# A change to a kernel

A Trainium2 kernel in Tile for eight cores. Each change is traced through the code before it is run; then its result is given, and at the end why.

## The reference

~~~python
import numpy as np
import jax
import jax.numpy as jnp
def _softmax(x, axis=-1):
    return jax.nn.softmax(x, axis=axis)
def _gelu(x):
    return jax.nn.gelu(x, approximate=True)
def _silu(x):
    return jax.nn.silu(x)
def _sigmoid(x):
    return jax.nn.sigmoid(x)
def _layernorm(x, axis=-1, eps=1e-5):
    m = jnp.mean(x, axis=axis, keepdims=True)
    v = jnp.var(x, axis=axis, keepdims=True)
    return (x - m) / jnp.sqrt(v + eps)
def _scatter_add(tgt, idx, src, axis=0):
    return tgt.at[idx].add(src)
def _segment_sum(src, seg, n):
    return jax.ops.segment_sum(src, seg, n)
kernel_name = 'mk_adj_resnorm_d2_adj_64_948a06'
def setup_float32(seed: int = 0):
    np.random.seed(seed)
    _w = jnp.asarray
    def _rec_inputs():
        import jax
        import jax.numpy as jnp
        _gk = jax.random.key(0)
        x = -0.006082 + 1.001 * jax.random.normal(jax.random.fold_in(_gk, 1), (128, 128, 64), jnp.float32)
        _w = (1.0 + jnp.arange(128, dtype=jnp.float32)) ** -0.5
        _w = _w / _w.mean()
        _pij = jnp.clip(0.0625 * _w[:, None] * _w[None, :], 0.0, 1.0)
        _a = jax.random.uniform(jax.random.fold_in(_gk, 2), (128, 128, 128)) < _pij
        _a = jnp.logical_or(_a, jnp.swapaxes(_a, -1, -2))
        _a = jnp.logical_or(_a, jnp.eye(128, dtype=bool))
        _af = _a.astype(jnp.float32)
        _af = _af * jax.random.uniform(jax.random.fold_in(_gk, 3), (128, 128, 128), jnp.float32, 0.05, 4.42607)
        adj = _af
        return x, adj
    x, adj = _rec_inputs()
    def _L0_gnn_setup():
        import jax, jax.numpy as jnp
        import numpy as np
        key = jax.random.key(0)
        ks = jax.random.split(key, 6)
        B, N, F, H, O = (2, 512, 64, 192, 64)
        x = jax.random.normal(ks[0], (B, N, F), dtype=jnp.float32)
        adj = jax.random.normal(ks[1], (B, N, N), dtype=jnp.float32)
        W1 = jax.random.normal(ks[2], (2 * F, H), dtype=jnp.float32) * (1.0 / np.sqrt(2 * F))
        b1 = jax.random.normal(ks[3], (H,), dtype=jnp.float32) * 0.02
        W2 = jax.random.normal(ks[4], (H, O), dtype=jnp.float32) * (1.0 / np.sqrt(H))
        b2 = jax.random.normal(ks[5], (O,), dtype=jnp.float32) * 0.02
        return {'x': x, 'adj': adj, 'W1': W1, 'b1': b1, 'W2': W2, 'b2': b2}
    _L0_gnn_all = _L0_gnn_setup()
    _L0_gnn_in = {k: v for k, v in _L0_gnn_all.items() if k in ('W1', 'b1', 'W2', 'b2', )}
    del _L0_gnn_all
    def _L1_gnn_setup():
        import jax, jax.numpy as jnp
        import numpy as np
        B, N, H = (4, 4096, 64)
        key = jax.random.key(0)
        ks = jax.random.split(key, 12)
        s = 1.0 / np.sqrt(H)
        h = jax.random.normal(ks[0], (B, N, H), dtype=jnp.float32)
        A = jax.random.uniform(ks[1], (B, N, N), dtype=jnp.float32)
        W1 = jax.random.normal(ks[2], (H, H), dtype=jnp.float32) * s
        b1 = jnp.zeros((H,), dtype=jnp.float32)
        W2 = jax.random.normal(ks[3], (H, H), dtype=jnp.float32) * s
        b2 = jnp.zeros((H,), dtype=jnp.float32)
        W_ih = jax.random.normal(ks[4], (3 * H, H), dtype=jnp.float32) * s
        b_ih = jnp.zeros((3 * H,), dtype=jnp.float32)
        W_hh = jax.random.normal(ks[5], (3 * H, H), dtype=jnp.float32) * s
        b_hh = jnp.zeros((3 * H,), dtype=jnp.float32)
        return {'h': h, 'A': A, 'W1': W1, 'b1': b1, 'W2': W2, 'b2': b2, 'W_ih': W_ih, 'b_ih': b_ih, 'W_hh': W_hh, 'b_hh': b_hh}
    _L1_gnn_all = _L1_gnn_setup()
    _L1_gnn_in = {k: v for k, v in _L1_gnn_all.items() if k in ('W1', 'b1', 'W2', 'b2', 'W_ih', 'b_ih', 'W_hh', 'b_hh', )}
    del _L1_gnn_all
    return {
        "x": x,
        "adj": adj,
        "L0_gnn_W1": _L0_gnn_in["W1"],
        "L0_gnn_b1": _L0_gnn_in["b1"],
        "L0_gnn_W2": _L0_gnn_in["W2"],
        "L0_gnn_b2": _L0_gnn_in["b2"],
        "L1_gnn_W1": _L1_gnn_in["W1"],
        "L1_gnn_b1": _L1_gnn_in["b1"],
        "L1_gnn_W2": _L1_gnn_in["W2"],
        "L1_gnn_b2": _L1_gnn_in["b2"],
        "L1_gnn_W_ih": _L1_gnn_in["W_ih"],
        "L1_gnn_b_ih": _L1_gnn_in["b_ih"],
        "L1_gnn_W_hh": _L1_gnn_in["W_hh"],
        "L1_gnn_b_hh": _L1_gnn_in["b_hh"],
    }
def reference_float32(x, adj, L0_gnn_W1, L0_gnn_b1, L0_gnn_W2, L0_gnn_b2, L1_gnn_W1, L1_gnn_b1, L1_gnn_W2, L1_gnn_b2, L1_gnn_W_ih, L1_gnn_b_ih, L1_gnn_W_hh, L1_gnn_b_hh):
    import jax
    import jax.numpy as jnp
    def _L0_gnn_ref(x, adj, W1, b1, W2, b2):
        import jax, jax.numpy as jnp
        import numpy as np
        F = x.shape[-1]
        mask = (adj > 0.0).astype(x.dtype)
        W1a, W1b = (W1[:F], W1[F:])
        xj_proj = x @ W1a
        diff = x[:, :, None, :] - x[:, None, :, :]
        h = jax.nn.relu(xj_proj[:, :, None, :] + diff @ W1b + b1)
        hm = jnp.einsum('bjkh,bjk->bjh', h, mask)
        deg = jnp.sum(mask, axis=-1)
        return hm @ W2 + deg[..., None] * b2
    def _L1_gnn_ref(h, A, W1, b1, W2, b2, W_ih, b_ih, W_hh, b_hh):
        import jax, jax.numpy as jnp
        import numpy as np
        B, N, H = (4, 4096, 64)
        m = jax.nn.relu(jnp.einsum('bnh,hk->bnk', h, W1) + b1)
        m = jax.nn.relu(jnp.einsum('bnh,hk->bnk', m, W2) + b2)
        msg = jax.nn.relu(jnp.einsum('bij,bjh->bih', A, m))
        gi = jnp.einsum('bnh,gh->bng', msg, W_ih) + b_ih
        gh = jnp.einsum('bnh,gh->bng', h, W_hh) + b_hh
        i_r, i_z, i_n = jnp.split(gi, 3, axis=-1)
        h_r, h_z, h_n = jnp.split(gh, 3, axis=-1)
        r = jax.nn.sigmoid(i_r + h_r)
        z = jax.nn.sigmoid(i_z + h_z)
        n = jnp.tanh(i_n + r * h_n)
        return (1.0 - z) * n + z * h
    x = _layernorm(x + _L0_gnn_ref(x, adj, L0_gnn_W1, L0_gnn_b1, L0_gnn_W2, L0_gnn_b2), axis=-1)
    x = _layernorm(x + _L1_gnn_ref(x, adj, L1_gnn_W1, L1_gnn_b1, L1_gnn_W2, L1_gnn_b2, L1_gnn_W_ih, L1_gnn_b_ih, L1_gnn_W_hh, L1_gnn_b_hh), axis=-1)
    return x
_drawn_inputs = setup_float32
def setup_float32(seed=0):
    import zlib
    import numpy as np
    out = dict(_drawn_inputs(seed))
    spreads = {'L1_gnn_b1': (0.0, 0.1),
     'L1_gnn_b2': (0.0, 0.1),
     'L1_gnn_b_ih': (0.0, 0.8),
     'L1_gnn_b_hh': (0.0, 0.8)}
    factors = {'L0_gnn_b1': 3.024}
    for name, (base, spread) in spreads.items():
        noise = np.random.default_rng([zlib.crc32(name.encode()), seed]).standard_normal(out[name].shape)
        drawn = base * np.exp(spread * noise) if base else spread * noise
        out[name] = jnp.asarray(drawn.astype(out[name].dtype))
    for name, factor in factors.items():
        out[name] = (out[name] * factor).astype(out[name].dtype)
    return out
def setup_inputs():
    return {k: jnp.asarray(v).astype(jnp.bfloat16) for k, v in setup_float32(0).items()}
def reference(**inputs):
    out = reference_float32(**{k: v.astype(jnp.float32) for k, v in inputs.items()})
    return jax.tree.map(lambda v: v.astype(jnp.bfloat16), out)
~~~

## The kernel

This version passes the check below.

~~~python
import concourse.bass as bass
from concourse import mybir
from concourse.masks import make_identity
from contextlib import ExitStack
from types import SimpleNamespace
F32 = mybir.dt.float32
BF = mybir.dt.bfloat16
ALU = mybir.AluOpType
ACTF = mybir.ActivationFunctionType
NB = 16
SIZES = (2, 4, 4, 4, 2)
STARTS = (0, 2, 6, 10, 14)
NG = len(SIZES)
GM = max(SIZES)
LSIZES = (4, 4, 4, 3, 1)
LSTARTS = (0, 4, 8, 12, 15)
NL = len(LSIZES)
PG = {STARTS[g] + q: (g, q) for g in range(NG) for q in range(SIZES[g])}
H = 192
S1N = 16
S2N = 8
V2 = 96
LIMIT = V2
MAGIC = 12582912.0
UO = (0, 2, 4, 1, 3, 5)
OFF = 255.0
MAXP = ((0, 0), (0, 1), (1, 0), (1, 1), (2, 0))
ORDER0 = tuple(("p", i, a) for i in range(4) for a in range(2)) + (("o", 0), ("o", 1), ("o", 2))
ORDER = (("p", 0, 0), ("p", 2, 1), ("p", 0, 1), ("o", 0), ("p", 1, 0), ("o", 1), ("p", 1, 1), ("o", 2), ("p", 2, 0), ("p", 3, 0), ("p", 3, 1))
def input_shard_spec():
    s = ("core_a", "core_b", "hbm")
    return {"x": (s, None, None), "adj": (s, None, None)}
def kernel(tc, ins, outs):
    nc = tc.nc
    x, adj, out = ins["x"], ins["adj"], outs[0]
    SUB, MUL, ADD, MAX = ALU.subtract, ALU.mult, ALU.add, ALU.max
    es0 = ExitStack()
    es = ExitStack()
    fin = es0.enter_context(tc.tile_pool(name="fin", bufs=1))
    pool = lambda name, bufs, **kw: es.enter_context(tc.tile_pool(name=name, bufs=bufs, **kw))
    cst = es0.enter_context(tc.tile_pool(name="cst", bufs=1))
    dram = es0.enter_context(tc.tile_pool(name="dram", bufs=1, space=bass.MemoryType.DRAM))
    E = SimpleNamespace()
    E.psD = pool("psD", 4, space=bass.MemoryType.PSUM)
    E.psH = pool("psH", 1, space=bass.MemoryType.PSUM)
    E.psM = pool("psM", 3, space=bass.MemoryType.PSUM)
    E.pq = pool("pq", 9)
    E.pxp = pool("pxp", 8)
    E.rp = pool("rp", 30)
    E.oh = pool("oh", 2)
    E.grp = pool("grp", 2)
    E.grl = pool("grl", 4)
    E.sm = pool("sm", 4)
    es.enter_context(tc.manual_schedule(engines={mybir.EngineType.PE, mybir.EngineType.Activation, mybir.EngineType.DVE, mybir.EngineType.Pool}))
    adjn = cst.tile([128, NB, 128], BF, name="adjn")
    xn = cst.tile([128, NB, 65], BF, name="xn")
    wt = cst.tile([65, 2, H], BF, name="wt")
    g0 = SIZES[0]
    warm = cst.tile([128, 1], F32, name="warm")
    nc.vector.memset(warm[:], 0.0)
    nc.vector.memset(xn[:, :, 64:65], 1.0)
    nc.sync.dma_start(out=adjn[:, 0:g0, :], in_=adj[0:g0].rearrange("b j k -> j b k"))
    nc.sync.dma_start(out=xn[:, 0:g0, 0:64], in_=x[0:g0].rearrange("b n f -> n b f"))
    nc.sync.dma_start(out=wt[0:64], in_=ins["L0_gnn_W1"].rearrange("(t f) h -> f t h", t=2))
    nc.vector.memset(wt[64:65, 1, :], 0.0)
    nc.sync.dma_start(out=wt[64:65, 0, :], in_=ins["L0_gnn_b1"][None, :])
    nc.scalar.activation(out=warm[:], in_=warm[:], func=ACTF.Sigmoid)
    for a, e in ((2, 6), (6, NB)):
        nc.sync.dma_start(out=adjn[:, a:e, :], in_=adj[a:e].rearrange("b j k -> j b k"))
        nc.sync.dma_start(out=xn[:, a:e, 0:64], in_=x[a:e].rearrange("b n f -> n b f"))
    ident = cst.tile([128, 128], BF, name="ident")
    make_identity(nc, ident[:])
    uinc = cst.tile([128, 128], BF, name="uinc")
    nc.gpsimd.memset(uinc[:], 1.0)
    nc.gpsimd.affine_select(out=uinc[:], in_=uinc[:], pattern=[[1, 128]], compare_op=ALU.is_ge, fill=0.0, base=0, channel_multiplier=-1)
    iov = cst.tile([128, V2], F32, name="iov")
    nc.gpsimd.iota(iov[:], pattern=[[1, V2]], base=0, channel_multiplier=0, allow_small_or_imprecise_dtypes=True)
    ustr = cst.tile([128, 128], BF, name="ustr")
    nc.vector.tensor_tensor(out=ustr[:], in0=uinc[:], in1=ident[:], op=SUB)
    uoff = cst.tile([128, 128], BF, name="uoff")
    nc.vector.scalar_tensor_tensor(out=uoff[:], in0=ident[:], scalar=-OFF, in1=uinc[:], op0=MUL, op1=ADD)
    ones = cst.tile([128, 128], BF, name="ones")
    nc.vector.memset(ones[:], 1.0)
    offc = cst.tile([128, 1], F32, name="offc")
    nc.vector.memset(offc[:], OFF)
    w1 = cst.tile([65, 2, H], BF, name="w1")
    nident = cst.tile([128, 128], BF, name="nident")
    nc.gpsimd.tensor_scalar(out=nident[:], in0=ident[:], scalar1=-1.0, scalar2=0.0, op0=MUL, op1=ADD)
    e1 = cst.tile([128, 4, 4, 32], BF, name="e1")
    for p in range(4):
        nc.gpsimd.tensor_copy(out=e1[:, p], in_=nident[:, 32 * p:32 * p + 32][:, None, :].broadcast_to([128, 4, 32]))
    w2 = cst.tile([128, 2, 64], BF, name="w2")
    b2bc = cst.tile([128, 64], BF, name="b2bc")
    g1 = cst.tile([65, 65], BF, name="g1")
    g2 = cst.tile([65, 64], BF, name="g2")
    wih = cst.tile([65, 192], BF, name="wih")
    whh = cst.tile([65, 192], BF, name="whh")
    stks = [cst.tile([65, GM, 128], BF, name=f"stk{i}") for i in range(2)]
    cofr = cst.tile([128, GM, V2], BF, name="cofr")
    b1n = cst.tile([128, 32], BF, name="b1n")
    b1p = cst.tile([128, 32], BF, name="b1p")
    b2s = cst.tile([128, 2, 32], BF, name="b2s")
    hsb = []
    for i in range(3):
        m = cst.tile([128, 2, 256], BF, name=f"hsb{i}")
        nc.gpsimd.memset(m[:, :, H:], 0.0)
        hsb.append(m)
    x1s = []
    for i in range(2):
        t = cst.tile([128, GM, 65], BF, name=f"x1_{i}")
        nc.vector.memset(t[:, :, 64:65], 1.0)
        x1s.append(t)
    b2z = cst.tile([128, 32], BF, name="b2z")
    nc.vector.memset(b2z[:], 0.0)
    stall = cst.tile([128, 3, NB], F32, name="stall")
    live, sparse = [0], [True]
    tasks = []
    def need():
        while live[0] >= 3:
            yield
    def ps(shape, dt, name):
        live[0] += 1
        return E.psM.tile(shape, dt, name=name, tag="m")
    def free():
        live[0] -= 1
    half = cst.tile([128, GM], F32, name="half")
    nc.vector.memset(half[:], -0.5)
    nc.vector.memset(cofr[:], 0.0)
    nc.gpsimd.tensor_scalar(out=cofr[0:1], in0=iov[0:1][:, None, :].broadcast_to([1, GM, V2]), scalar1=float(S2N), scalar2=float(S1N), op0=MUL, op1=ADD)
    def late_constants():
        for t in stks:
            nc.gpsimd.memset(t[64:65], 1.0)
        iv = lambda n: ident[:].rearrange("p (s v) -> p s v", v=n)
        f32_ = cst.tile([128, 2, 32], BF, name="f32_")
        nc.gpsimd.tensor_tensor(out=f32_[:], in0=iv(32)[:, 0:2], in1=iv(32)[:, 2:4], op=ADD)
        nc.gpsimd.tensor_tensor(out=b1p[:], in0=f32_[:, 0], in1=f32_[:, 1], op=ADD)
        nc.gpsimd.tensor_scalar(out=b1n[:], in0=b1p[:], scalar1=-1.0, scalar2=0.0, op0=MUL, op1=ADD)
        nc.gpsimd.memset(b2s[:], 0.0)
        for c in range(2):
            nc.gpsimd.tensor_tensor(out=b2s[:, c, 16 * c:16 * c + 16], in0=b1p[:, 0:16], in1=b1p[:, 16:32], op=ADD)
        nc.gpsimd.memset(w2[:], 0.0)
        nc.gpsimd.memset(g1[:], 0.0)
        nc.gpsimd.memset(g1[64:65, 64:65], 1.0)
        nc.sync.dma_start(out=w2[:, 0, :], in_=ins["L0_gnn_W2"][0:128, :])
        nc.sync.dma_start(out=w2[0:64, 1, :], in_=ins["L0_gnn_W2"][128:192, :])
        nc.sync.dma_start(out=b2bc[:], in_=ins["L0_gnn_b2"][None, :].broadcast_to([128, 64]))
        nc.sync.dma_start(out=g1[0:64, 0:64], in_=ins["L1_gnn_W1"][:, :])
        nc.sync.dma_start(out=g1[64:65, 0:64], in_=ins["L1_gnn_b1"][None, :])
        nc.sync.dma_start(out=g2[0:64], in_=ins["L1_gnn_W2"][:, :])
        nc.sync.dma_start(out=g2[64:65], in_=ins["L1_gnn_b2"][None, :])
        nc.sync.dma_start(out=wih[64:65, 0:64], in_=ins["L1_gnn_b_ih"][None, 128:192])
        nc.sync.dma_start(out=wih[64:65, 64:192], in_=ins["L1_gnn_b_ih"][None, 0:128])
        nc.sync.dma_start(out=whh[64:65, :], in_=ins["L1_gnn_b_hh"][None, :])
        wstk = cst.tile([96, 2, 128], BF, name="wstk")
        nc.sync.dma_start(out=wstk[:, :, 0:64], in_=ins["L1_gnn_W_ih"].rearrange("(t p) h -> p t h", t=2))
        nc.sync.dma_start(out=wstk[:, :, 64:128], in_=ins["L1_gnn_W_hh"].rearrange("(t p) h -> p t h", t=2))
        for _ in range(24):
            yield
        yield from need()
        pw = ps([128, 2, 96], BF, "pw")
        for t in range(2):
            nc.tensor.transpose(pw[:, t, :], wstk[:, t, :], ident[0:96, 0:96])
        yield
        yield
        pwf = pw[:].rearrange("p t g -> p (t g)")
        nc.scalar.copy(wih[0:64, 64:192], pwf[0:64, 0:128])
        nc.scalar.copy(wih[0:64, 0:64], pwf[0:64, 128:192])
        nc.scalar.copy(whh[0:64, :], pwf[64:128, :])
        free()
        yield
    scr = [dram.tile([32, 4, H], BF, name=f"scr{b}") for b in range(NB)]
    outacc = fin.tile([128, NB, 64], BF, name="outacc")
    every = fin.tile([128, 8, NB, 64], BF, name="every")
    S, RPN, AE, PX, HT, R = {}, {}, {}, {}, {}, {}
    AT, MT, S1, S2, AVT, NINV, MD = {}, {}, {}, {}, {}, {}, {}
    s1n, s2n = [0] * NG, [0] * NG
    flat = lambda t: t.rearrange("p a k -> p (a k)")
    def prep_p(g):
        G, b0 = SIZES[g], STARTS[g]
        yield from need()
        pt = ps([65, GM, 128], BF, "pt")
        for q in range(G):
            nc.tensor.transpose(pt[:, q, :], xn[:, b0 + q, :], ident[:])
        yield
        xt = E.grp.tile([65, GM, 128], BF, name="xtr")
        nc.scalar.copy(xt[:, 0:G], pt[:, 0:G])
        free()
        yield
        if g == 0:
            nc.vector.scalar_tensor_tensor(out=w1[:, 0, :], in0=wt[:, 0, :], scalar=-1.0, in1=wt[:, 1, :], op0=MUL, op1=SUB)
            nc.vector.tensor_scalar(out=w1[:, 1, :], in0=wt[:, 1, :], scalar1=-1.0, scalar2=None, op0=MUL)
        else:
            yield
        for q in range(G):
            b = b0 + q
            yield from need()
            pp = ps([128, 2, H], F32, "pp")
            nc.tensor.matmul(flat(pp[:]), xt[:, q, :], flat(w1[:]), start=True, stop=True)
            yield
            s = E.pq.tile([128, 2, H], BF, name="s")
            nc.scalar.copy(s[:], pp[:])
            free()
            S[b] = s
            if g > 0:
                nc.sync.dma_start(out=scr[b][:].rearrange("v p h -> p v h"), in_=s[:, 0, :])
                px = E.pxp.tile([128, 4, H], BF, name="px")
                nc.sync.dma_start(out=px[:], in_=scr[b][:].rearrange("v p h -> v (p h)")[None].broadcast_to([4, 32, 4 * H]))
                PX[b] = px
            yield
    def rpn(g):
        for q in range(SIZES[g]):
            b = STARTS[g] + q
            rp = E.pq.tile([128, H], BF, name="rp")
            nc.gpsimd.tensor_scalar(out=rp[:], in0=S[b][:, 0, :], scalar1=0.0, scalar2=NINV[g][:, q:q + 1], op0=ALU.min, op1=MUL)
            RPN[b] = rp
            yield
    def make_s1(g, r1):
        G = SIZES[g]
        s1 = E.oh.tile([128, GM * 4, S1N, 32], BF, name="s1")
        S1[g] = s1
        r1v = r1[:, 0:G].rearrange("p q (a v) -> p (q a) v", v=32)
        for s in range(S1N):
            nc.vector.tensor_scalar(out=s1[:, 0:G * 4, s, :], in0=r1v, scalar1=float(s + 1), scalar2=None, op0=ALU.is_equal)
            s1n[g] = s + 1
            if s % 2 == 1 or g > 1:
                yield
        if g > 0:
            md = E.grl.tile([128, GM, 128], BF, name="md")
            for a in range(2):
                thr = 4.0 * sum(m[1] == a for m in MAXP)
                nc.vector.tensor_scalar(out=md[:, 0:G, 64 * a:64 * a + 64], in0=r1[:, 0:G, 64 * a:64 * a + 64], scalar1=thr, scalar2=None, op0=ALU.is_le)
            MD[g] = md
        yield
    def make_s2(g, r2):
        G = SIZES[g]
        s2 = E.oh.tile([128, GM * 6, S2N, 16], BF, name="s2")
        S2[g] = s2
        r2v = r2[:, 0:G].rearrange("p q (t v) -> p (q t) v", v=16)
        pl = g >= 2
        for s in range(S2N):
            s2n[g] = s + 1
            (nc.gpsimd if pl else nc.vector).tensor_scalar(out=s2[:, 0:G * 6, s, :], in0=r2v, scalar1=float(s + 1), scalar2=None, op0=ALU.is_equal)
            if pl:
                yield
                yield
                if s % 2:
                    yield
            elif s % 2 == 1:
                yield
    def prep_a(g):
        G, b0 = SIZES[g], STARTS[g]
        yield from need()
        pa = ps([128, GM, 128], BF, "pa")
        for q in range(G):
            nc.tensor.transpose(pa[:, q, :], adjn[:, b0 + q, :], ident[:])
        yield
        at = E.grl.tile([128, GM, 128], BF, name="at")
        mt = E.grl.tile([128, GM, 128], BF, name="mt")
        if g == 0:
            nc.vector.tensor_scalar(out=mt[:, 0:G], in0=pa[:, 0:G], scalar1=0.0, scalar2=None, op0=ALU.is_gt)
        nc.scalar.copy(at[:, 0:G], pa[:, 0:G])
        free()
        yield
        if g > 0:
            nc.vector.tensor_scalar(out=mt[:, 0:G], in0=at[:, 0:G], scalar1=0.0, scalar2=None, op0=ALU.is_gt)
            yield
        yield from need()
        pr = ps([128, GM, 128], F32, "pr")
        nc.tensor.matmul(flat(pr[:, 0:G]), uoff[:], flat(mt[:, 0:G]), start=True, stop=True)
        yield from need()
        dg = ps([128, GM], F32, "dg")
        for q in range(G):
            nc.tensor.matmul(dg[:, q:q + 1], mt[:, q, :], ones[:, 0:1], start=True, stop=True)
        yield
        r1 = E.grp.tile([128, GM, 128], BF, name="r1")
        nc.scalar.activation(out=r1[:, 0:G], in_=pr[:, 0:G], func=ACTF.Identity, bias=offc[:])
        free()
        d16 = E.sm.tile([128, GM], F32, name="d16")
        nc.vector.tensor_scalar(out=d16[:, 0:G], in0=dg[:, 0:G], scalar1=float(S1N), scalar2=None, op0=SUB)
        free()
        yield
        c1 = E.sm.tile([128, GM], F32, name="c1")
        nc.vector.tensor_scalar(out=c1[:, 0:G], in0=d16[:, 0:G], scalar1=0.0, scalar2=(S2N - 1) / 2.0, op0=MAX, op1=ADD)
        if g > 0:
            yield
        nc.vector.tensor_scalar(out=c1[:, 0:G], in0=c1[:, 0:G], scalar1=1.0 / S2N, scalar2=MAGIC, op0=MUL, op1=ADD)
        if g > 0:
            yield
        cb = E.sm.tile([128, GM], BF, name="cb")
        nc.vector.tensor_scalar(out=cb[:, 0:G], in0=c1[:, 0:G], scalar1=MAGIC, scalar2=None, op0=SUB)
        if g > 0:
            yield
            yield
        yield from need()
        se = ps([128, 3, GM], F32, "se")
        nc.tensor.matmul(se[:, 0, 0:G], ustr[:], cb[:, 0:G], start=True, stop=True)
        nc.tensor.matmul(se[:, 1, 0:G], uinc[:], cb[:, 0:G], start=True, stop=True)
        nc.tensor.matmul(se[:, 2, 0:G], ones[:], cb[:, 0:G], start=True, stop=True)
        if g <= 1:
            tasks.append((g, make_s1(g, r1)))
        yield
        if g > 0:
            yield
        st = stall[:, :, b0:b0 + G]
        nc.scalar.copy(st, se[:, :, 0:G])
        free()
        ni = E.sm.tile([128, GM], F32, name="ni")
        nc.vector.scalar_tensor_tensor(out=ni[:, 0:G], in0=cb[:, 0:G], scalar=float(S2N), in1=d16[:, 0:G], op0=MUL, op1=SUB)
        NINV[g] = ni
        yield from need()
        pn = ps([128, GM, 128], BF, "pn")
        for q in range(G):
            nc.tensor.transpose(pn[:, q, :], r1[:, q, :], ident[:])
        yield
        a0 = E.grp.tile([128, GM, V2], BF, name="a0")
        a1 = E.grp.tile([128, GM, V2], BF, name="a1")
        ib = iov[:, None, :].broadcast_to([128, G, V2])
        nc.vector.tensor_tensor(out=a0[:, 0:G], in0=ib, in1=st[:, 0, :, None].broadcast_to([128, G, V2]), op=ALU.is_ge)
        r1n = E.grp.tile([128, GM, 128], BF, name="r1n")
        nc.scalar.copy(r1n[:, 0:G], pn[:, 0:G])
        free()
        yield
        nc.vector.tensor_tensor(out=a1[:, 0:G], in0=ib, in1=st[:, 1, :, None].broadcast_to([128, G, V2]), op=ALU.is_ge)
        st8 = E.sm.tile([128, GM], BF, name="st8")
        nc.vector.tensor_scalar(out=st8[:, 0:G], in0=st[:, 0, :], scalar1=float(S2N), scalar2=None, op0=MUL)
        yield
        am = E.grl.tile([128, GM, V2], BF, name="am")
        nc.vector.tensor_tensor(out=am[:, 0:G], in0=a1[:, 0:G], in1=a0[:, 0:G], op=SUB)
        tasks.append((g, make_ae(g, am)))
        if g > 1:
            tasks.append((g, make_s1(g, r1)))
        yield
        if g > 0:
            yield
            yield
            yield
        yield from need()
        r2p = ps([128, GM, V2], F32, "r2p")
        nc.tensor.matmul(flat(r2p[:, 0:G]), ones[:], flat(cofr[:, 0:G]), start=True, stop=False, skip_group_check=True)
        for q in range(G):
            nc.tensor.matmul(r2p[:, q, :], r1n[:, q, :], am[:, q, :], start=False, stop=False, skip_group_check=True)
            nc.tensor.matmul(r2p[:, q, :], st8[:, q:q + 1].broadcast_to([128, 128]), am[:, q, :], start=False, stop=True, skip_group_check=True)
        yield
        r2 = E.grp.tile([128, GM, V2], BF, name="r2")
        nc.scalar.mul(r2[:, 0:G], r2p[:, 0:G], -1.0)
        free()
        yield
        tasks.append((g, make_s2(g, r2)))
        yield from need()
        pat = ps([V2, GM, 128], BF, "pat")
        for q in range(G):
            nc.tensor.transpose(pat[:, q, :], am[:, q, :], ident[:])
        yield
        avt = E.grl.tile([V2, GM, 128], BF, name="avt")
        nc.scalar.mul(avt[:, 0:G], pat[:, 0:G], -1.0)
        free()
        AT[g], MT[g], AVT[g] = at, mt, avt
        yield
        while any(STARTS[g] + q not in S for q in range(G)):
            yield
        tasks.append((g, rpn(g)))
    def make_ae(g, am):
        for q in range(SIZES[g]):
            ae = E.pq.tile([128, 6, S2N, 16], BF, name="ae")
            nc.gpsimd.tensor_copy(out=ae[:], in_=am[:, q, :].rearrange("p (u v) -> p u v", v=16)[:, :, None, :].broadcast_to([128, 6, S2N, 16]))
            AE[STARTS[g] + q] = ae
            yield
            yield
    def pair(b, g, q, o):
        kind, *o = o
        d = E.psD.tile([128, 512], F32, name="d")
        use_max = g > 0 and kind == "p" and tuple(o) in MAXP
        for i in range(2):
            dd = d[:, H * i:H * i + H]
            if kind == "p":
                p = 2 * o[1] + i
                lt = S1[g][:, 4 * q + p, 4 * o[0]:4 * o[0] + 4].rearrange("p s v -> p (s v)")
                if not use_max:
                    nc.tensor.matmul(dd, e1[:, p].rearrange("p s v -> p (s v)"), S[b][:, 0, :], start=True, stop=False)
                nc.tensor.matmul(dd, lt, S[b][:, 1, :], start=use_max, stop=True)
            else:
                u = UO[2 * o[0] + i]
                nc.tensor.matmul(dd, AE[b][:, u].rearrange("p s v -> p (s v)"), S[b][:, 0, :], start=True, stop=False)
                nc.tensor.matmul(dd, S2[g][:, 6 * q + u].rearrange("p s v -> p (s v)"), S[b][:, 1, :], start=False, stop=True)
        def evac():
            r = E.rp.tile([128, 2, H], BF, name="r")
            rf = r[:].rearrange("p a h -> p (a h)")
            if use_max:
                nc.vector.tensor_tensor(out=rf, in0=d[:, 0:2 * H], in1=PX[b][:, 2 * o[1]:2 * o[1] + 2].rearrange("p a h -> p (a h)"), op=ALU.min)
            elif kind == "p" and o[0] in (1, 3) and o[1] == 0:
                nc.vector.tensor_scalar(out=rf, in0=d[:, 0:2 * H], scalar1=0.0, scalar2=None, op0=MAX)
            else:
                nc.scalar.activation(out=rf, in_=d[:, 0:2 * H], func=ACTF.Relu)
            R[b][(kind, *o)] = r
        return evac
    def finish(b, g, q):
        hm = E.psH.tile([128, 2, H], F32, name="hm")
        mm = lambda p, k, lt, rhs, st, sp: nc.tensor.matmul(hm[32 * p:32 * p + 32, k, :], lt, rhs, start=st, stop=sp, skip_group_check=True)
        for c in range(2):
            for k, u in enumerate(UO):
                p, cu = divmod(u, 2)
                if cu == c:
                    mm(p, 1, b2s[:, c, :], R[b][("o", k // 2)][:, k % 2, :], c == 0, c == 1)
            if c == 0:
                mm(3, 1, b2z[:], R[b][("o", 0)][:, 0, :], True, True)
        for c in range(4):
            for p in range(4):
                w = b1n if g > 0 and (c, p // 2) in MAXP else b1p
                mm(p, 0, w[:], R[b][("p", c, p // 2)][:, p % 2, :], c == 0, False)
        for p in range(4):
            mm(p, 0, ident[:, 32 * p:32 * p + 32], RPN[b][:], False, g == 0)
        if g > 0:
            for p in range(4):
                mm(p, 0, MD[g][:, q, 32 * p:32 * p + 32], S[b][:, 1, :], False, True)
        yield
        hs = hsb[b % 3]
        nc.scalar.copy(hs[:, :, 0:H], hm[:])
        yield
        yield
        yield from need()
        ht = ps([128, 2, 128], F32, "ht")
        for hh in range(2):
            nc.tensor.matmul(ht[:, hh, :], hs[:, 0, 128 * hh:128 * hh + 128], ident[:], start=True, stop=False)
            nc.tensor.matmul(ht[:, hh, :], hs[0:V2, 1, 128 * hh:128 * hh + 128], AVT[g][:, q, :], start=False, stop=True)
        yield
        h = E.pq.tile([128, 2, 128], BF, name="h")
        nc.scalar.copy(h[:], ht[:])
        free()
        HT[b] = h
        if b + 1 in LSTARTS or b == NB - 1:
            tasks.insert(0, (99, l1([l for l in range(NL) if LSTARTS[l] <= b][-1])))
        yield
    def layernorm(o, xi, G):
        mvt = E.sm.tile([128, GM, 2], F32, name="mvt")
        sts = []
        for q in range(G):
            st = E.sm.tile([128, 6], F32, name="bst")
            nc.vector.bn_stats(out=st[:], in_=xi[:, q, :])
            sts.append(st)
            if q == 1 and G > 2:
                for i in range(2):
                    nc.vector.bn_aggr(out=mvt[:, i, :], in_=sts[i][:])
                yield
        for i in range(2 if G > 2 else 0, G):
            nc.vector.bn_aggr(out=mvt[:, i, :], in_=sts[i][:])
        yield
        yield
        rs = E.sm.tile([128, GM], F32, name="rs")
        ve = E.sm.tile([128, GM], F32, name="ve")
        nc.vector.tensor_scalar(out=ve[:, 0:G], in0=mvt[:, 0:G, 1], scalar1=1e-5, scalar2=None, op0=ADD)
        nc.gpsimd.tensor_tensor(out=rs[:, 0:G], in0=ve[:, 0:G], in1=half[:, 0:G], op=ALU.pow)
        xc = E.grp.tile([128, GM, 64], F32, name="xc")
        nc.vector.tensor_tensor(out=xc[:, 0:G], in0=xi[:, 0:G], in1=mvt[:, 0:G, 0:1].broadcast_to([128, G, 64]), op=SUB)
        yield
        yield
        yield
        yield
        yield
        nc.vector.tensor_tensor(out=o, in0=xc[:, 0:G], in1=rs[:, 0:G, None].broadcast_to([128, G, 64]), op=MUL)
        yield
    fsrc = cst.tile([128, 8], F32, name="fsrc")
    fall = cst.tile([128, 8, 8], F32, name="fall")
    fint = cst.tile([128, 2], mybir.dt.int32, name="fint")
    ecc = es.enter_context(ExitStack())
    cc = ecc.enter_context(tc.collective(replica_groups=[list(range(8))], shared_outs=[every[:], fall[0:1]], sems=NL + 1))
    def flag_send():
        fm = E.sm.tile([128, 1], F32, name="fm")
        nc.vector.reduce_max(out=fm[0:1], in_=stall[0:1, 2, :], axis=mybir.AxisListType.X)
        yield
        nc.vector.tensor_scalar(out=fsrc[0:1], in0=fm[0:1].broadcast_to([1, 8]), scalar1=float(LIMIT), scalar2=None, op0=ALU.is_gt)
        yield
        cc.remote_dma_broadcast_einops(fall[0:1], fsrc[0:1], remote_sem=cc.sems[NL], repeat="R p f -> S p R f")
        yield
    def flag_receive():
        cc.wait_inc(cc.sems[NL], 16, acquire=[fall[0:1]])
        yield
        fr = E.sm.tile([128, 1], F32, name="fr")
        nc.vector.reduce_max(out=fr[0:1], in_=fall[0:1].rearrange("p a b -> p (a b)"), axis=mybir.AxisListType.X)
        yield
        nc.vector.tensor_copy(out=fint[0:1, 0:1], in_=fr[0:1])
        yield
    def send(g):
        sl = slice(LSTARTS[g], LSTARTS[g] + LSIZES[g])
        cc.remote_dma_broadcast_einops(every[:, :, sl, :].rearrange("p r b f -> p r (b f)"), outacc[:, sl, :].rearrange("p b f -> p (b f)"), remote_sem=cc.sems[g], repeat="R p f -> S p R f")
    def receive(g):
        sl = slice(LSTARTS[g], LSTARTS[g] + LSIZES[g])
        cc.wait_inc(cc.sems[g], 16, acquire=[every[:, :, sl, :]])
        for b in range(LSTARTS[g], LSTARTS[g] + LSIZES[g]):
            nc.sync.dma_start(out=out.rearrange("(r b) p f -> p r b f", r=8)[:, :, b, :], in_=every[:, :, b, :])
    def l1(g):
        G, b0 = LSIZES[g], LSTARTS[g]
        yield from need()
        zp = ps([128, GM, 64], F32, "zp")
        for q in range(G):
            b = b0 + q
            nc.tensor.matmul(zp[:, q, :], HT[b][:, 0, :], w2[:, 0, :], start=True, stop=False)
            nc.tensor.matmul(zp[:, q, :], HT[b][:, 1, :], w2[:, 1, :], start=False, stop=False)
            nc.tensor.matmul(zp[:, q, :], MT[PG[b][0]][:, PG[b][1], :], b2bc[:], start=False, stop=True)
        yield
        xr = E.grp.tile([128, GM, 64], F32, name="xr")
        nc.vector.tensor_tensor(out=xr[:, 0:G], in0=zp[:, 0:G], in1=xn[:, b0:b0 + G, 0:64], op=ADD)
        free()
        yield
        x1 = x1s[g % 2]
        yield from layernorm(x1[:, 0:G, 0:64], xr, G)
        yield
        yield
        yield from need()
        xt = ps([65, GM, 128], BF, "xt")
        for q in range(G):
            nc.tensor.transpose(xt[:, q, :], x1[:, q, :], ident[:])
        yield
        x1t = E.grp.tile([65, GM, 128], BF, name="x1t")
        nc.scalar.copy(x1t[:, 0:G], xt[:, 0:G])
        stk = stks[g % 2]
        free()
        yield
        yield
        yield from need()
        m1p = ps([65, GM * 128], F32, "m1p")
        nc.tensor.matmul(m1p[:, 0:G * 128], g1[:], flat(x1t[:, 0:G]), start=True, stop=True)
        yield
        m1 = E.grp.tile([65, GM, 128], BF, name="m1")
        nc.scalar.activation(out=flat(m1[:, 0:G]), in_=m1p[:, 0:G * 128], func=ACTF.Relu)
        free()
        yield
        yield
        yield from need()
        m2p = ps([128, GM, 64], F32, "m2p")
        for q in range(G):
            nc.tensor.matmul(m2p[:, q, :], m1[:, q, :], g2[:], start=True, stop=True)
        yield
        m2 = E.grp.tile([128, GM, 64], BF, name="m2")
        nc.scalar.activation(out=m2[:, 0:G], in_=m2p[:, 0:G], func=ACTF.Relu)
        free()
        yield
        yield
        yield from need()
        msp = ps([64, GM, 128], F32, "msp")
        for q in range(G):
            nc.tensor.matmul(msp[:, q, :], m2[:, q, :], AT[PG[b0 + q][0]][:, PG[b0 + q][1], :], start=True, stop=True)
        yield
        nc.scalar.activation(out=stk[0:64, 0:G], in_=msp[:, 0:G], func=ACTF.Relu)
        free()
        yield
        yield
        rz = E.grp.tile([128, GM, 128], BF, name="rz")
        nn = E.grp.tile([128, GM, 64], BF, name="nn")
        c1 = E.grp.tile([128, GM, 64], BF, name="gc1")
        c2 = E.grp.tile([128, GM, 64], BF, name="gc2")
        def gate(hh):
            n = min(2, G - 2 * hh)
            yield from need()
            gp = ps([128, 2, 256], F32, "gp")
            for u in range(n):
                nc.tensor.matmul(gp[:, u, 64:256], x1t[:, 2 * hh + u, :], whh[:], start=u == 0, stop=False, skip_group_check=True)
            for u in range(n):
                nc.tensor.matmul(gp[:, u, 0:192], stk[:, 2 * hh + u, :], wih[:], start=False, stop=True, skip_group_check=True)
            sl = slice(2 * hh, 2 * hh + n)
            yield
            nc.scalar.activation(out=rz[:, sl, :], in_=gp[:, 0:n, 64:192], func=ACTF.Sigmoid)
            yield
            t1 = E.grp.tile([128, 2, 64], F32, name="t1")
            nc.vector.tensor_tensor(out=t1[:, 0:n], in0=gp[:, 0:n, 192:256], in1=rz[:, sl, 0:64], op=MUL)
            yield
            nc.vector.tensor_tensor(out=t1[:, 0:n], in0=gp[:, 0:n, 0:64], in1=t1[:, 0:n], op=ADD)
            free()
            yield
            nc.scalar.activation(out=nn[:, sl, :], in_=t1[:, 0:n], func=ACTF.Tanh)
            yield
        gates = [gate(hh) for hh in range((G + 1) // 2)]
        k = 0
        while gates:
            gates = [x_ for x_ in gates if next(x_, 1) is None]
            k += 1
            if k == 4:
                nc.vector.tensor_scalar(out=c2[:, 0:G], in0=rz[:, 0:G, 64:128], scalar1=-1.0, scalar2=1.0, op0=MUL, op1=ADD)
                nc.vector.scalar_tensor_tensor(out=c1[:, 0:G], in0=rz[:, 0:G, 64:128], scalar=1.0, in1=x1[:, 0:G, 0:64], op0=ADD, op1=MUL)
            if gates:
                yield
        t4 = E.grp.tile([128, GM, 64], F32, name="t4")
        nc.vector.tensor_tensor(out=c2[:, 0:G], in0=nn[:, 0:G], in1=c2[:, 0:G], op=MUL)
        yield
        nc.vector.tensor_tensor(out=t4[:, 0:G], in0=c2[:, 0:G], in1=c1[:, 0:G], op=ADD)
        yield
        yield from layernorm(outacc[:, b0:b0 + G, :], t4, G)
        if sparse[0]:
            send(g)
        yield
    def dense():
        with ExitStack() as ds:
            dp = lambda name, bufs, **kw: ds.enter_context(tc.tile_pool(name="dn_" + name, bufs=bufs, **kw))
            E.psH = dp("psH", 2, space=bass.MemoryType.PSUM)
            E.psM = dp("psM", 3, space=bass.MemoryType.PSUM)
            one, two, E.pq, E.grp, E.sm = dp("one", 1), dp("two", 2), dp("pq", 5), dp("grp", 2), dp("sm", 4)
            z = one.tile([128, 128, 32], BF, name="z")
            nc.vector.memset(z[:], 0.0)
            dscr = [dram.tile([128, H], BF, name=f"dscr{b}") for b in range(NB)]
            for g in range(NG):
                G, b0 = SIZES[g], STARTS[g]
                pa = E.psM.tile([128, GM, 128], BF, name="pa", tag="m")
                for q in range(G):
                    nc.tensor.transpose(pa[:, q, :], adjn[:, b0 + q, :], ident[:])
                AT[g] = E.grp.tile([128, GM, 128], BF, name="at")
                nc.scalar.copy(AT[g][:, 0:G], pa[:, 0:G])
                MT[g] = E.grp.tile([128, GM, 128], BF, name="mt")
                nc.vector.tensor_scalar(out=MT[g][:, 0:G], in0=AT[g][:, 0:G], scalar1=0.0, scalar2=None, op0=ALU.is_gt)
                pt = E.psM.tile([65, GM, 128], BF, name="pt", tag="m")
                for q in range(G):
                    nc.tensor.transpose(pt[:, q, :], xn[:, b0 + q, :], ident[:])
                xt = E.grp.tile([65, GM, 128], BF, name="xtr")
                nc.scalar.copy(xt[:, 0:G], pt[:, 0:G])
                for q in range(G):
                    b = b0 + q
                    mt = MT[g][:, q, :]
                    pp = E.psM.tile([128, 2, H], F32, name="pp", tag="m")
                    nc.tensor.matmul(flat(pp[:]), xt[:, q, :], flat(w1[:]), start=True, stop=True)
                    sq = two.tile([128, 2, H], BF, name="sq")
                    nc.scalar.copy(sq[:], pp[:])
                    nc.sync.dma_start(out=dscr[b][:], in_=sq[:, 0, :])
                    for a in range(4):
                        zo = z[:, 32 * a:32 * a + 32, :].rearrange("p j c -> p (j c)")[:, 0:1024:33]
                        nc.vector.tensor_scalar(out=zo, in0=mt[:, 32 * a:32 * a + 32], scalar1=-1.0, scalar2=None, op0=MUL)
                    hm = E.psH.tile([128, H], F32, name="hm")
                    for a in range(4):
                        nc.tensor.matmul(hm[32 * a:32 * a + 32, :], mt[:, 32 * a:32 * a + 32], sq[:, 1, :], start=True, stop=False, skip_group_check=True)
                    for a in range(4):
                        pb = two.tile([128, 32, H], BF, name="pb")
                        nc.sync.dma_start(out=pb[:], in_=dscr[b][32 * a:32 * a + 32, :][None].broadcast_to([128, 32, H]))
                        nc.vector.tensor_tensor(out=pb[:], in0=pb[:], in1=sq[:, 1:2, :].broadcast_to([128, 32, H]), op=ALU.min)
                        for i in range(32):
                            nc.tensor.matmul(hm[32 * a:32 * a + 32, :], z[:, 32 * a + i, :], pb[:, i, :], start=False, stop=i == 31, skip_group_check=True)
                    hs = two.tile([128, 256], BF, name="hs")
                    nc.vector.memset(hs[:, H:], 0.0)
                    nc.scalar.copy(hs[:, 0:H], hm[:])
                    ht = E.psM.tile([128, 2, 128], F32, name="ht", tag="m")
                    for hh in range(2):
                        nc.tensor.matmul(ht[:, hh, :], hs[:, 128 * hh:128 * hh + 128], ident[:], start=True, stop=True)
                    HT[b] = E.pq.tile([128, 2, 128], BF, name="h")
                    nc.scalar.copy(HT[b][:], ht[:])
                    if b + 1 in LSTARTS or b == NB - 1:
                        for _ in l1([l for l in range(NL) if LSTARTS[l] <= b][-1]):
                            pass
            with tc.collective(replica_groups=[list(range(8))], shared_outs=[every[:]], sems=1) as dc:
                dc.remote_dma_broadcast_einops(every[:].rearrange("p r b f -> p r (b f)"), outacc[:].rearrange("p b f -> p (b f)"), remote_sem=dc.sems[0], repeat="R p f -> S p R f")
                dc.wait_inc(dc.sems[0], 16, acquire=[every[:]])
            for b in range(NB):
                nc.sync.dma_start(out=out.rearrange("(r b) p f -> p r b f", r=8)[:, :, b, :], in_=every[:, :, b, :])
    def step(upto=99):
        for t in list(tasks):
            if t[0] <= upto and t in tasks and next(t[1], 1) is not None:
                tasks.remove(t)
    def run(key):
        while any(t[0] <= key for t in tasks):
            step(key)
    tasks += [(0, prep_a(0)), (0, prep_p(0))]
    pending = None
    evs = []
    for g in range(NG):
        if g == 0:
            while s1n[0] < 4:
                step()
            tasks.append((1, late_constants()))
        if g == NG - 1:
            tasks.append((99, flag_send()))
        if g + 1 < NG:
            tasks += [(g + 1, prep_a(g + 1)), (g + 1, prep_p(g + 1))]
        for q in range(SIZES[g]):
            b = STARTS[g] + q
            R[b] = {}
            for j, o in enumerate(ORDER0 if g == 0 else ORDER):
                if g == 0:
                    while (s1n[0] < 4 * o[1] + 4 or b not in S) if o[0] == "p" else (s2n[0] < S2N or b not in AE):
                        step(0)
                ev = pair(b, g, q, o)
                if b == NB - 1 and j == 8:
                    tasks.append((99, flag_receive()))
                if j == 3 and pending is not None:
                    tasks.insert(0, (98, finish(*pending)))
                step()
                if g == 0:
                    step(1)
                ev()
            pending = (b, g, q)
        run(g + 1)
    tasks.insert(0, (98, finish(*pending)))
    run(99)
    flag = nc.values_load(fint[0:1, 0:1], min_val=0, max_val=1)
    for g in range(NL):
        receive(g)
    es.close()
    with tc.If(flag > 0):
        sparse[0] = False
        dense()
    es0.close()
~~~

## The check

Each version is built for the chip and then run in the instruction-level simulator with its race detector on. The run must end, and the outputs must be finite and agree with the reference within bounds. A version can fail by a data race, a semaphore race, a deadlock, NaN or inf, wrong values, a read of memory that it has not written, or a refusal by the build. The simulator fills memory that was never written with NaN and refuses most reads of bytes that still belong to an earlier tile. Tile gives a tile its slot at its first write; tiles of one tag take their slots in the order in which the code first writes them, while other ready work may be reordered; a deadlock over slots is found when the kernel is built.

## Change 1, to the kernel above

~~~diff
--- before.py
+++ after.py
@@ -12,8 +12,8 @@
 STARTS = (0, 2, 6, 10, 14)
 NG = len(SIZES)
 GM = max(SIZES)
-LSIZES = (4, 4, 4, 3, 1)
-LSTARTS = (0, 4, 8, 12, 15)
+LSIZES = (2, 4, 4, 3, 2, 1)
+LSTARTS = (0, 2, 6, 10, 13, 15)
 NL = len(LSIZES)
 PG = {STARTS[g] + q: (g, q) for g in range(NG) for q in range(SIZES[g])}
 H = 192
@@ -211,7 +211,7 @@
         for q in range(SIZES[g]):
             b = STARTS[g] + q
             rp = E.pq.tile([128, H], BF, name="rp")
-            nc.gpsimd.tensor_scalar(out=rp[:], in0=S[b][:, 0, :], scalar1=0.0, scalar2=NINV[g][:, q:q + 1], op0=ALU.min, op1=MUL)
+            nc.scalar.activation(out=rp[:], in_=S[b][:, 0, :], func=ACTF.Relu, scale=NINV[g][:, q:q + 1])
             RPN[b] = rp
             yield
     def make_s1(g, r1):
@@ -296,7 +296,7 @@
         nc.tensor.matmul(se[:, 0, 0:G], ustr[:], cb[:, 0:G], start=True, stop=True)
         nc.tensor.matmul(se[:, 1, 0:G], uinc[:], cb[:, 0:G], start=True, stop=True)
         nc.tensor.matmul(se[:, 2, 0:G], ones[:], cb[:, 0:G], start=True, stop=True)
-        if g <= 1:
+        if g == 0:
             tasks.append((g, make_s1(g, r1)))
         yield
         if g > 0:
@@ -305,7 +305,7 @@
         nc.scalar.copy(st, se[:, :, 0:G])
         free()
         ni = E.sm.tile([128, GM], F32, name="ni")
-        nc.vector.scalar_tensor_tensor(out=ni[:, 0:G], in0=cb[:, 0:G], scalar=float(S2N), in1=d16[:, 0:G], op0=MUL, op1=SUB)
+        nc.vector.scalar_tensor_tensor(out=ni[:, 0:G], in0=cb[:, 0:G], scalar=-float(S2N), in1=d16[:, 0:G], op0=MUL, op1=ADD)
         NINV[g] = ni
         yield from need()
         pn = ps([128, GM, 128], BF, "pn")
@@ -327,7 +327,7 @@
         am = E.grl.tile([128, GM, V2], BF, name="am")
         nc.vector.tensor_tensor(out=am[:, 0:G], in0=a1[:, 0:G], in1=a0[:, 0:G], op=SUB)
         tasks.append((g, make_ae(g, am)))
-        if g > 1:
+        if g > 0:
             tasks.append((g, make_s1(g, r1)))
         yield
         if g > 0:
@@ -408,7 +408,7 @@
                 w = b1n if g > 0 and (c, p // 2) in MAXP else b1p
                 mm(p, 0, w[:], R[b][("p", c, p // 2)][:, p % 2, :], c == 0, False)
         for p in range(4):
-            mm(p, 0, ident[:, 32 * p:32 * p + 32], RPN[b][:], False, g == 0)
+            mm(p, 0, nident[:, 32 * p:32 * p + 32], RPN[b][:], False, g == 0)
         if g > 0:
             for p in range(4):
                 mm(p, 0, MD[g][:, q, 32 * p:32 * p + 32], S[b][:, 1, :], False, True)
~~~

### Trace

1. Hunks in order.
 - `LSIZES`/`LSTARTS`: six layer-1 groups, starts 0, 2, 6, 10, 13, 15; `NL` = 6. Touches `cc.sems`, `x1s[g % 2]`, `stks[g % 2]`, tags in `grp`, `sm`, `pq` ("h"), `grl` (at, mt), and slices of `outacc` and `every`.
 - `rpn`: the Pool `tensor_scalar` becomes an ACT Relu with a pointer scale; tag rp in `pq`.
 - `if g == 0` and `if g > 0`: `make_s1(1)` is appended later.
 - `ni`: sign flipped.
 - `finish`: `ident` becomes `nident` for the RPN term.

2. Coverage. 2+4+4+3+2+1 = 16, and each start is the previous start plus its size. In `finish`, `b + 1 in LSTARTS or b == NB - 1` fires at b = 1, 5, 9, 12, 14, 15, and the last l with `LSTARTS[l] <= b` is 0, 1, 2, 3, 4, 5. Every batch therefore lands in exactly one l1, after its `HT[b]` is set.

3. Semaphores. `sems=NL + 1` gives 7. Groups use indices 0..5 and the flag uses `cc.sems[NL]` = 6, so none is shared. `send(g)` and `receive(g)` use the same `sl`, and the slices are disjoint. A two-batch message has 128 elements per partition, between sizes already used. The Trainium skill gives 256 semaphores per core; the builder's own limit is not printed.

4. Does l1(0) now start before its weights exist? finish(1) is inserted at b=2, j=3; its fifth call, at j=7, inserts l1(0), whose first call is at j=8. Batch 2 is in group 1, and `run(g + 1)` with g=0 has already exhausted every task of key ≤ 1. That includes `late_constants`, so `w2`, `b2bc`, `g1`, `g2`, `wih`, `whh` and row 64 of `stks` are written earlier in the code. `MT[0]` and `AT[0]` are set as well. That run closes the question.

5. Persistent buffers `x1s` and `stks`: can a later l1 overwrite one that an earlier l1 still needs? Program order decides the values here. The tightest pair of equal parity is l1(3) and l1(5).
 - l1(3) is inserted at b=13, j=7 and runs from j=8: 3 calls in b=13, 11 in b=14, 11 in b=15, so 25 calls. finish(15) then needs 5 calls before l1(5) is inserted, which makes 30.
 - l1(3), G=3: zp and xr take 2 calls, the layernorm writes x1 at about call 13, and the gate matmuls that read `stk` and `x1t` come at about call 28. `c1`, the last reader of x1, comes with k == 4 at about call 31.
 - l1(5), G=1, writes x1 at its call 10, which is l1(3)'s call 40. It writes `stk` at about call 24, later still.
 The margin is about ten calls for x1.

6. Could stalls in `need()` use up those ten calls? In batches 14 and 15 there are no prep tasks, because `g + 1 < NG` is false. l1(3)'s competitors are finish's `ht`, held for one call, and l1(4), which is 22 calls behind and is in its layernorm while l1(3) has its gates. Three live tiles are seldom reached, so the order holds.
 The even pair l1(2) and l1(4) is looser: l1(2) starts 33 calls before l1(3), so l1(4) writes x1 near l1(2)'s call 67 against a last read near 32.

7. Slots in `grp` (2 per tag). The third owner, l1(5), writes `x1t` near l1(3)'s call 45, and l1(3) last reads its own at 26. `rz` comes near 56 against 31. For `xc`, l1(4)'s first lives over calls 27–32, l1(5)'s over 35–40, and l1(3)'s second over 36–41; at most two overlap. l1(4) takes slots of l1(2), which ends before l1(4) begins near its call 56. In `sm`, `bst` has 4 slots, and the two-batch path `range(2 if G > 2 else 0, G)` aggregates both entries. No first write precedes the older tile's last reader.

8. Long-lived slots. `h` has 9: h(9) needs h(0), read by l1(0) at b=2; h(15) needs h(6), read by l1(2) at b=10. `at` and `mt` have 4: group 4's are written from b=10 on, and group 0's last reader, l1(0), issued at b=2. The change moves these readers earlier.

9. `dense()` uses the same lists. `at`/`mt` have 2 slots there; l1(4) covers batches 13 and 14, in groups 3 and 4, both alive. `h` has 5 slots and at most four batches wait. This holds.

10. Sign of the invalid-slot term. `cb` is ceil(max(deg-16, 0)/8): d16 = 0 gives 3.5/8 → 0, 1 gives 0.5625 → 1, 8 gives 1.4375 → 1, 9 gives 1.5625 → 2. So 8·cb − d16 ≥ 0 always; for deg = 10 it is 6. The new `ni` is −8·cb + d16 ≤ 0, its exact negative.
 Relu(S·ni) with ni = −n equals n·max(−S, 0) = −n·min(S, 0), the negative of the old `rp`. For n = 6 and S = −0.5: old −3, new +3, and the matmul with `nident` restores −3. For S = 0.5 both give 0, and n = 0 gives 0. bf16 rounding is symmetric. NINV has no other reader, and `RPN` only the changed `mm`.

11. Legality and order of the new ACT instruction. The Trainium skill's ScalarE page allows the scale as a per-partition [128,1] pointer operand; it is F32 in SBUF, and input and output are bf16 in SBUF. Relu is filler in every table set, so no table is missing. The reads are S (written by ACT) and `ni` (written by DVE), both issued earlier; Tile orders them.

12. Could ACT now block on an `rp` slot? rp(b) needs finish(b−9). Group 3's rp(13), issued during batches 6–9, needs finish(4), issued at b=5, j=3. rp(15) needs finish(6), issued at b=7. All waits point backwards, so ACT cannot wait on work behind itself.

13. Is `nident` ready? It is written on Pool from `ident` before any task runs, holding −1 on the diagonal, and `e1` already reads it.

14. `make_s1(1)` later. It keeps key 1, so `run(1)` completes S1[1] and MD[1] before batch 2. `r1(1)` still holds its `grp` slot: r1(2) takes r1(0)'s, and r1(3) comes after `run(1)`. The `g == 0` loops wait on `s1n[0]`, whose task is still appended early, and on nothing of group 1.

15. Weighing. Nothing found fails. The riskiest new access is l1(5)'s write of `x1s[1]` against l1(3)'s read for `c1`, closed by the 25 calls from b=13 plus five of `finish(15)` before l1(5) begins. The sign flip closes through `nident`. The forecast is a pass, with slight doubt over the tail overlap of three l1 groups.

Verdict before the run: it passes the check (chance of passing: 88 in 100).

### Result

The version passed the check.

## Why change 1 passed

A near version gave wrong values:

~~~text
AssertionError: relative error 2.945588e-01 > 2e-2
assert 0.2945587848766091 < 0.02
~~~

From that version to this one:

~~~diff
--- before.py
+++ after.py
@@ -306,5 +306,5 @@
         free()
         ni = E.sm.tile([128, GM], F32, name="ni")
-        nc.vector.scalar_tensor_tensor(out=ni[:, 0:G], in0=cb[:, 0:G], scalar=float(S2N), in1=d16[:, 0:G], op0=MUL, op1=SUB)
+        nc.vector.scalar_tensor_tensor(out=ni[:, 0:G], in0=cb[:, 0:G], scalar=-float(S2N), in1=d16[:, 0:G], op0=MUL, op1=ADD)
         NINV[g] = ni
         yield from need()
@@ -409,5 +409,5 @@
                 mm(p, 0, w[:], R[b][("p", c, p // 2)][:, p % 2, :], c == 0, False)
         for p in range(4):
-            mm(p, 0, ident[:, 32 * p:32 * p + 32], RPN[b][:], False, g == 0)
+            mm(p, 0, nident[:, 32 * p:32 * p + 32], RPN[b][:], False, g == 0)
         if g > 0:
             for p in range(4):
~~~

The riskiest edit is the move of `rpn` from a Pool `min` to `func=ACTF.Relu` with `scale=NINV[g][:, q:q + 1]`. The old term was n·min(S,0), with n = 8·cb − d16, never negative; it cancels what the empty slots contribute. Relu(S·scale) can only return the negative half of S if the scale is negative.

The passing version makes it so: `scalar=-float(S2N)` with `op1=ADD` gives `ni` = −n, so ACT writes Relu(−n·S) = −n·min(S,0). The line with `nident[:, 32 * p:32 * p + 32]` then multiplies by −1 in the matmul, and n·min(S,0) reaches `hm` again.

The near version kept `ni` = +n and `ident`. There ACT writes n·max(S,0): for n = 6, S = 0.5 it adds +3 where 0 is due, and for S = −0.5 it adds 0 where −3 is due. Everything stays finite, so the run ended with "relative error 2.945588e-01 > 2e-2". Both differing lines are needed: by the algebra, either one alone still leaves the wrong half or the wrong sign (not run).

The deciding rule is this identity, read from the code with the ScalarE page's out = func(scale * in + bias). On a chip this is not run.

The trace in hindsight. The forecast was right. Step 10 decided it: it carried the sign through `ni`, Relu and `nident`, and its values for `cb` recount correctly.

Step 8 is false, in two sentences. Step 8 says "group 0's last reader, l1(0), issued at b=2". Only its `zp` matmuls, which read `MT[0]`, issue there; `msp`, which reads `AT[0]`, is l1(0)'s call 22, at b=4 without stalls. That is still before b=10, so the conclusion stands. Its closing "The change moves these readers earlier" fails for h(6): the old `LSTARTS` gave batch 6 to l1(1), which read it at b=8, and the new lists give it to l1(2) at b=10. That is still before h(15), which `finish(15)` writes after the last batch.

Step 6 rested on a guess, "Three live tiles are seldom reached"; the pass settles that doubt, and step 3's about the builder's semaphore limit, for the checker only.

To carry over. When a `min` term is moved to an ACT Relu with a per-partition scale, work one positive and one negative input through the sign of the scale and through the matrix that later adds the term.
